# A change to a kernel

A Trainium2 kernel in raw Bass. Each change is traced through the code before it is run; then its result is given, and at the end why.

## The kernel

This version passes the check below. Parts that the changes do not touch are left out, as marked.

~~~python
import numpy as np
def kernel_body(
    nc, x, side, cond_t, null_kv, mask, g_in, null_bias, wq, wkv, wo, router_t,
    w1, b1, w2, b2, wt_t, wg_t, moe_gate, moe_up, moe_down, sw_gate, sw_up, sw_down,
    gate_w_t, gate_b, expert_w_t, expert_b, g_out, out,
):
    from contextlib import ExitStack
    import concourse.bass as bass
    from concourse import mybir
    F32 = mybir.dt.float32
    BF16 = mybir.dt.bfloat16
    F16 = mybir.dt.float16
    I32 = mybir.dt.int32
# ... lines 14 to 16 left out
    AXX = mybir.AxisListType.X
    P = 128
    B, S, D = 16, 256, 256
    KD = D // P
    NB = S // P
    T = B * S
    NC = T // P
    H, DH = 16, 64
    INNER = H * DH
    NPAIR = H // 2
    W0, W1C = 1 + P, 1 + S
    SW = W0 + W1C
    EPS = 1e-5
    BIG = float(2.0 ** 100)
    QL = S // 4
    KEY0 = S - QL
    LW = QL + 1
    NTW = B // 2
    E0, FF = 8, 1024
    NF = FF // P
# ... lines 37 to 45 left out
    E2 = 8
    RT = 3
# ... lines 48 to 51 left out
    with ctx:
        def sb(name, shape, dt=F32):
            return ctx.enter_context(nc.sbuf_tensor(name, shape, dt))
        def sem(name):
            return ctx.enter_context(nc.semaphore(name))
        psum = ctx.enter_context(nc.psum_tensor("psum", [P, 8, 512], F32))
        bank = [psum[:, k, :] for k in range(8)]
        tokens = sb("tokens", [P, NC, D])
        big_w = sb("big_w", [P, E0 * KD * FF])
        arena = sb("arena", [P, 23216])
# ... lines 62 to 64 left out
            def take(self, *shape, rows=P):
                n = int(np.prod(shape))
                ap = self.base[0:rows, self.at:self.at + n]
                self.at += n
                assert self.at <= self.base.shape[1], self.at
                if len(shape) == 2:
                    ap = ap.rearrange("p (a b) -> p a b", b=shape[1])
                if len(shape) == 3:
                    ap = ap.rearrange("p (a b c) -> p a b c", b=shape[1], c=shape[2])
                return ap
        ident = sb("ident", [P, P])
        ones = sb("ones", [P, P])
        before = sb("before", [P, P])
# ... lines 78 to 81 left out
        ones_bf = sb("ones_bf", [P, P], BF16)
# ... lines 83 to 87 left out
        nb_bc = sb("nb_bc", [P, H])
# ... lines 89 to 96 left out
        A = Arena(arena)
# ... lines 98 to 106 left out
        L = Arena(arena)
        L.at = A.at
        bias = A.take(H, SW)
# ... lines 110 to 117 left out
        NSIM, NPR, NPN, NPT = 4, 2, 4, 4
# ... lines 119 to 128 left out
        bias_l = L.take(NPAIR, LW)
# ... lines 130 to 134 left out
        q_l = L.take(NPAIR, P)
        k_l = L.take(2, LW)
# ... lines 137 to 139 left out
        pt_l = [L.take(NPAIR * P) for _ in range(2)]
# ... lines 141 to 273 left out
        Y.at = max(G.at, E0 * NF * D + Z.at)
# ... lines 275 to 296 left out
        X = Arena(big_w)
        X.at = V.at
        y_null = units[:, :, :].rearrange("p a b -> p (a b)")[:, 0:2 * D].bitcast(F32).rearrange("p (a d) -> p a d", a=2)
        ew_s = X.take(KD, E2, D)
        EBW = E2 * D // P
        eb_rows = X.take(E2 * D // 2).bitcast(BF16)
# ... lines 303 to 306 left out
        gb_bc = X.take(E2)
        NU = NC // 2
        N = Arena(arena)
        p_s = N.take(NC, D)
# ... lines 311 to 316 left out
        N.at = NC * D
# ... lines 318 to 320 left out
        c_mid = [N.take(M1) for _ in range(RT)]
        c_midt = [N.take(M1) for _ in range(RT)]
        c_y = [N.take(D) for _ in range(RT)]
        N.at = NC * D
        yk = [N.take(2 * NB, D) for _ in range(RT)]
        z_s = [N.take(NB, D) for _ in range(RT)]
        z_t = [N.take(KD, S) for _ in range(RT)]
# ... lines 328 to 344 stand in the diff
        gnm = Q.take(NC)
        gex = Q.take(NC, E1)
# ... lines 347 to 368 left out
        leak = [Q.take(S) for _ in range(NSH)]
        gu = [Q.take(2 * S) for _ in range(NSH)]
        mid = [[Q.take(S) for _ in range(NSH)] for _ in range(2)]
        token2_i = sb("token2_i", [P, NC], I32)
# ... lines 373 to 385 stand in the diff
        ld_w = sem("ld_w")
        ld_bias = sem("ld_bias")
# ... lines 388 to 392 left out
        ld_v = sem("ld_v")
        const = sem("const")
        gconst = sem("gconst")
        early = sem("early")
# ... lines 397 to 405 stand in the diff
        xnorm = sem("xnorm")
        x_ps = sem("x_ps")
# ... lines 408 to 433 left out
        h_st = [sem(f"h_st{k}") for k in range(4)]
# ... lines 435 to 456 left out
        y_st = [sem(f"y_st{k}") for k in range(2)]
# ... lines 458 to 481 left out
        c_yc = sem("c_yc")
        d_z1 = sem("d_z1")
# ... lines 484 to 490 stand in the diff
        d_exp = sem("d_exp")
        d_ok = sem("d_ok")
        d_e = sem("d_e")
        d_ge = sem("d_ge")
        d_r1 = sem("d_r1")
        d_res = sem("d_res")
        d_all = sem("d_all")
# ... lines 498 to 503 left out
        d_got = [sem(f"d_got{k}") for k in range(3)]
        d_st = [sem(f"d_st{k}") for k in range(3)]
# ... lines 506 to 515 stand in the diff
            eng.sem_inc(held)
        NSETUP = 8
# ... lines 518 to 525 left out
        def more_gates(eng):
            eng.wait_ge(d_all, 1)
            return eng.value_load(many_i[0:1, 0:1], min_val=0, max_val=1) == 1
        eb_in = sem("eb_in")
        eb_ok = sem("eb_ok")
        eb_set = sem("eb_set")
        NEB = 3
# ... lines 533 to 539 stand in the diff
        def unit(v):
            c = 4 * v if v < NU // 2 else 4 * (v - NU // 2) + 1
            return slice(c, c + NB + 1, NB), (c, c + NB)
        NULL_UNITS = {11: (0, 1), 12: (2, 3), 13: (4, 5), 14: (6, 7)}
# ... lines 544 to 551 stand in the diff
                eng.tensor_tensor(leak[q], gu[q][:, 0:S], leak[q], ALU.subtract).then_inc(a_lkd, 1)
                hold(eng, a_lkd, 2 * b + q + 1)
                eng.tensor_tensor(mid[u][q], leak[q], gu[q][:, S:], ALU.mult).then_inc(a_md, 1)
        @block.sync
        def _(sp):
            for s in h_st + y_st:
# ... lines 558 to 564 stand in the diff
                    sp.dma_start(x2[:, cs, :], xr[:, cs, :]).then_inc(ld_x2[u], 16)
            def load_shared():
# ... lines 567 to 571 left out
                ):
                    sp.dma_start(dst, src).then_inc(ld_v, 16)
            sp.dma_start(mask_u8, mask).then_inc(ld_mask, 16)
            for t in range(2):
                sp.dma_start(x_l[t * QL:(t + 1) * QL, :, :], late_x[t, KEY0:S, :, :]).then_inc(ld_x[0], 16)
            for dst, src in (
                (gin[:, :], g_in), (wkv_r, wkv.rearrange("(k p) n -> p k n", p=P)),
                (wq_s, wq.rearrange("(k p) n -> p k n", p=P)), (nb_bc[:, :], null_bias.partition_broadcast(P)),
                (nk_col[0:DH, :], null_kv[0:1, :].rearrange("a d -> d a")),
                (nk_col[DH:P, :], null_kv[0:1, :].rearrange("a d -> d a")),
                (nv_col[0:DH, :], null_kv[1:2, :].rearrange("a d -> d a")),
                (nv_col[DH:P, :], null_kv[1:2, :].rearrange("a d -> d a")),
                (gout[:, :], g_out), (router[:, :, :], router_t.rearrange("(k p) e -> p k e", p=P)),
            ):
                sp.dma_start(dst, src).then_inc(ld_w, 16)
            general = branch(sp)
            with sp.If(general):
                sp.wait_ge(ld_x[0], 32)
                for k in range(4):
                    n = NC // 4
                    sp.dma_start(tokens[:, k * n:(k + 1) * n, :], xr[:, k * n:(k + 1) * n, :]).then_inc(ld_x[k], 16)
                sp.dma_start(null_v[0:1, :], null_kv[1:2, :]).then_inc(ld_bias, 16)
                sp.dma_start(bias[:, :, 1:W0], side[:, 0:P, 0:P].rearrange("h q k -> q h k")).then_inc(ld_bias, 16)
                sp.dma_start(bias[:, :, W0 + 1:SW], side[:, P:S, :].rearrange("h q k -> q h k")).then_inc(ld_bias, 16)
# ... lines 596 to 599 left out
                with sp.Fori(0, NC // 4) as r:
                    for u in range(4):
                        sp.wait_ge(hnorm, 4 * r + u + 1)
                        sp.dma_start(h_dram[bass.ds((4 * r + u) * P, P), :], h_n[u]).then_inc(h_st[u], 16)
                load_x()
# ... lines 605 to 611 stand in the diff
                sp.dma_start(wo_s, wo.rearrange("(j p) n -> p j n", p=P)).then_inc(ld_wo, 16)
                sp.dma_start(big_w[:, :], w1).then_inc(ld_w1, 16)
                sp.wait_ge(hnorm, NTW + 1)
                sp.dma_start(h_late[0:1, :], h_l[0:1, NTW, :]).then_inc(l_hs, 16)
                sp.dma_start(h_late[1:, :].rearrange("(c p) d -> p c d", p=P), h_l[:, 0:NTW, :]).then_inc(l_hs, 16)
                sp.wait_ge(l_ht, (NTW + 2) // 2)
                sp.wait_ge(l_hs, 32)
# ... lines 619 to 627 left out
            outr = out.rearrange("(c p) d -> p c d", p=P)
# ... lines 629 to 631 left out
            def store_tiles(tiles, rows, late):
                def store_tile(i, u):
                    sp.wait_ge(dn_ev, i + 1 + 2)
                    sp.dma_start(rows[bass.ds(i * P, P), :], y_s[u]).then_inc(y_st[u], 16)
# ... lines 636 to 662 left out
            sp.wait_ge(ld_v, 16 * NLD2)
# ... lines 664 to 666 left out
            ):
                sp.dma_start(dst, src).then_inc(eb_in if dst is eb_f else ld_v, 16)
            sp.wait_ge(eb_ok, 7)
            for n in range(NEB):
                sp.dma_start(eb_rows[n:n + 1, :].rearrange("a (p k) -> a p k", k=EBW), eb_part[n]).then_inc(eb_set, 16)
            with sp.Fori(0, TILES2 // RT) as r:
# ... lines 673 to 690 stand in the diff
        @block.gpsimd
        def _(pool):
            pool.memset(ident[:, :], 0.0).then_inc(const, 1)
            pool.memset(ones[:, :], 1.0).then_inc(const, 1)
            pool.memset(ones_bf[:, :], 1.0).then_inc(const, 1)
# ... lines 696 to 719 left out
            with pool.If(general):
                pool.sem_inc(normed, NPR)
# ... lines 722 to 729 left out
                pool.wait_ge(ld_bias, 48)
                for c0 in (1, W0 + 1 + P):
                    pool.affine_select(out=bias[:, :, c0:c0 + P], in_=bias[:, :, c0:c0 + P], compare_op=ALU.is_ge, fill=-BIG,
                                       base=0, pattern=[[0, H], [-1, P]], channel_multiplier=1).then_inc(gconst, 1)
                pool.wait_ge(gsetup, NGSETUP)
                pool.sem_inc(gconst, 1)
                with pool.Fori(0, B) as b:
# ... lines 737 to 743 stand in the diff
                        pool.wait_ge(gconst, 1)
                    rows = bias_l[t * QL:(t + 1) * QL, :, 0:QL]
                    pool.affine_select(out=rows, in_=rows, compare_op=ALU.is_ge, fill=-BIG, base=0,
                                       pattern=[[0, NPAIR], [-1, QL]], channel_multiplier=1).then_inc(gconst, 1)
# ... lines 748 to 750 left out
                for t in range(2):
                    pool.iota(seq_i[t * QL:(t + 1) * QL, :], [[2 * KEY0, NTW]], base=(t + 1) * KEY0, channel_multiplier=0).then_inc(slots, 1)
                pool.wait_ge(slots, 3)
                pool.iota(row_i[:, :], [[KEY0, B]], base=-CAPACITY, channel_multiplier=1).then_inc(slots, 1)
                pool.wait_ge(gsetup, 5)
                for t in range(2):
                    pool.tensor_copy(bias_p[t][:, :, QL], bias_l[:, :, QL]).then_inc(slots, 1)
                pool.wait_ge(slots, 6)
                def masked_bias(c, first):
                    for t in range(2):
                        if not first:
                            hold(pool, l_sub, 2 * c - 1 + t)
                        pool.tensor_tensor(bias_p[t][:, :, 0:QL], bias_l[:, :, 0:QL],
                                           pen_l[:, bass.ds(2 * c + t, 1), :].broadcast_to([P, NPAIR, QL]), ALU.add).then_inc(l_bp, 1)
# ... lines 765 to 767 left out
            def gather_rows(dst, rows, idx, done):
                pool.indirect_dma_start(dst, None, rows, bass.IndirectOffsetOnAxis(ap=idx, axis=0)).then_inc(done, 16)
# ... lines 770 to 824 left out
        def _(pe):
            pe.sem_inc(g_ps, 2)
            b_s, b_t, b_pv, b_a, b_b = bank[0:2], bank[2:4], bank[4:6], bank[6], bank[7]
            def project_x(b, first):
# ... lines 829 to 841 left out
                for j in range(4):
                    bk = (b_a, b_b)[j % 2]
# ... lines 844 to 866 left out
            def qk(b, s):
                g, bk = b * H + s, b_s[s % 2]
                half = slice(DH * (s % 2), DH * (s % 2) + DH)
# ... lines 870 to 879 left out
            def turn(b, s):
                g, bk = b * H + s, b_t[s % 2]
# ... lines 882 to 934 left out
            def project_late_kv(c):
                pe.wait_ge(x_ev, c + 1)
                for k in range(KD):
                    pe.matmul(bank[7][:, 2 * P:3 * P], wk_s[:, k, :], xt_l[:, k, :], start=k == 0, stop=k == KD - 1)
                for t in range(2):
                    for k in range(KD):
                        mm = pe.matmul(bank[7][0:QL, 3 * P + t * DH:3 * P + (t + 1) * DH], xt_l[:, k, t * QL:(t + 1) * QL],
                                       wv_s[:, k, :], start=k == 0, stop=k == KD - 1)
                mm.then_inc(k_ps, 1)
            def project_late_q(c):
                for j in range(NPAIR):
                    for k in range(KD):
                        mm = pe.matmul(bank[j // 4][:, (j % 4) * P:(j % 4 + 1) * P], wq_s[:, k, j * P:(j + 1) * P], xt_l[:, k, :],
                                       start=k == 0, stop=k == KD - 1)
# ... lines 949 to 961 stand in the diff
                    mm = pe.transpose(bank[4 + j // 4][0:LW, (j % 4) * P:(j % 4 + 1) * P], ex_l[t][:, j, :], ident[:, :])
                mm.then_inc(l_t, 1)
# ... lines 964 to 970 stand in the diff
                    mm = pe.matmul(bk[:, 0:D], lhs(j), wo_s[:, j, :], start=j == 0, stop=j == NPAIR - 1)
                mm.then_inc(o_ps, 1)
            def attend_late(c, first, last):
# ... lines 974 to 981 left out
                if not last:
                    pe.wait_ge(v_ev, c + 1)
                    turn_late_x(c + 1)
                pe.wait_ge(l_sub, 2 * c + 1)
# ... lines 986 to 995 stand in the diff
                if not last:
                    if not first:
# ... lines 998 to 1048 left out
            def numbers(cells, n):
                assert E0 == E1 == E2
                return nc.values_load_multi_w_load_instructions(
                    cells, engines=[mybir.EngineType.PE], min_val=0, max_val=E0 - 1,
                    skip_runtime_bounds_check_because="a place among 8, or how many of 7 comparisons hold")[1]
# ... lines 1054 to 1203 left out
            def shared_down(b, u):
                pe.wait_ge(a_md, 2 * b + 2)
                if not isinstance(b, int) or b > 0:
                    pe.wait_ge(a_dc, b)
                for n in range(NB):
                    for q in range(NSH):
                        mm = pe.matmul(bank[6][:, n * D:(n + 1) * D], mid[u][q][:, n * P:(n + 1) * P], md_s[:, E1 + q, :],
                                       start=q == 0, stop=q == NSH - 1)
                mm.then_inc(a_d, 1)
            def shared(b, alone=False):
                for q in range(NSH):
                    shared_up(b, q, b == 0)
                if not alone:
                    shared_down(b - 1, (b - 1) % 2)
# ... lines 1218 to 1285 left out
            def choice_step(i, u, turn_no, e_down, e_up):
                static = isinstance(i, int)
# ... lines 1288 to 1308 left out
            def turn_z(b, u):
                pe.wait_ge(d_z, b + 1)
                if not isinstance(b, int) or b > 0:
                    pe.wait_ge(d_ztc, 2 * b)
                for k in range(KD):
                    for n in range(NB):
                        mm = pe.transpose(bank[0][:, k * S + n * P:k * S + (n + 1) * P], z_s[u][:, n, k * P:(k + 1) * P], ident[:, :])
                mm.then_inc(d_zt, 1)
# ... lines 1317 to 1370 stand in the diff
                    for n in range(NB):
                        o = bank[2 + e % 2][:, n * D:(n + 1) * D]
                        for k in range(KD):
                            pe.matmul(o, z_t[0][:, k, n * P:(n + 1) * P], ew_s[:, k, e, :], start=k == 0, stop=False)
                        mm = pe.matmul(o, ones_bf[:, :], eb_rows[:, e * D:(e + 1) * D], start=False, stop=True)
                    mm.then_inc(d_e, 1)
# ... lines 1377 to 1381 left out
        def _(act):
            act.sem_inc(t_eva, 1)
            b_a, b_b = bank[6], bank[7]
            def copies(b):
                act.wait_ge(x_ps, b + 1)
                act.copy(xn_t[:, :, 1:1 + S], b_a.rearrange("p (k t) -> p k t", k=KD)).then_inc(x_ev, 1)
                act.wait_ge(k_ps, b + 1)
                act.copy(k_t[:, 1:1 + S], b_b[:, 0:S]).then_inc(k_ev, 1)
                for j in range(4):
                    act.wait_ge(q_ps, 4 * b + j + 1)
                    act.copy(q_t[:, 2 * j:2 * j + 2, :], (b_a, b_b)[j % 2].rearrange("p (a t) -> p a t", a=2)).then_inc(q_ev, 1)
            def attend(b, more):
                for s in range(H):
# ... lines 1395 to 1397 left out
                    for n, (c0, c1) in enumerate(((0, W0), (W0, SW))):
                        a = act.activation(pr[:, s % NPR, c0:c1], sim[:, s % NSIM, c0:c1], ACT.Exp,
                                           bias=nmax[:, s % NSIM, n:n + 1], scale=-1.0,
# ... lines 1401 to 1490 left out
            def relu_half(j):
                e = act.value_load(tile_e[0:1, bass.ds(j, 1)], min_val=0, max_val=E0 - 1)
                hold(act, t_ps, j + 1)
                for f in range(NF // 2):
                    a = act.activation(act_t[:, f, :], bank[3][:, f * P:(f + 1) * P], ACT.Relu,
                                       bias=b1_s[:, bass.ds(e * NF + f, 1)])
# ... lines 1497 to 1514 left out
            def copy_shared(b):
                act.wait_ge(a_d, b + 1)
                act.copy(p_s[:, unit(b)[0], :], bank[6].rearrange("p (n d) -> p n d", n=NB)).then_inc(a_dc, 1)
# ... lines 1518 to 1525 left out
            def shared(b, alone=False):
                for q in range(NSH):
                    copy_up(b, q)
                if not alone:
                    copy_shared(b - 1)
# ... lines 1531 to 1543 left out
            act.copy(iota_rep, iota_f[:, :].unsqueeze(2).broadcast_to([P, P, NTC])).then_inc(rep_ok, 1)
            act.wait_ge(lsub, 2)
            act.activation(gex, gex, ACT.Exp, scale=0.5).then_inc(lexp, 1)
# ... lines 1547 to 1549 left out
            def choice_step(i, u, turn_no):
                static = isinstance(i, int)
                if not static or i < TILES2:
                    act.wait_ge(c_g, i + 1)
                    act.copy(c_gt[u], bank[0][:, 0:D].rearrange("p (k t) -> p k t", k=KD)).then_inc(c_gc, 1)
                if not static or 4 <= i:
# ... lines 1556 to 1559 left out
                    act.copy(c_y[w], bank[5][:, 0:D]).then_inc(c_yc, 1)
                if not static or 1 <= i < TILES2 + 1:
                    v = (u - 1) % RT
                    act.wait_ge(c_up, i)
                    act.copy(c_leak[v], bank[2 + v][:, 0:M1]).then_inc(c_lk, 1)
            for i in range(3 * RT):
                choice_step(i, i % RT, i // RT)
            with act.Fori(3, TILES2 // RT) as r:
                for u in range(RT):
# ... lines 1569 to 1624 stand in the diff
        @block.vector
        def _(dve):
            dve.sem_inc(dn_ev, 2)
            dve.sem_inc(t_evd, 1)
# ... lines 1629 to 1631 left out
            dve.tensor_reduce(early_f[:, :], mv[:, :, 0:KEY0], mybir.AxisListType.XY, ALU.max).then_inc(early, 1)
            dve.wait_ge(early, 1)
            dve.tensor_copy(early_i[:, :], early_f[:, :]).then_inc(early, 1)
            def scale_weights():
# ... lines 1636 to 1639 left out
                for k in range(KD):
                    dve.tensor_scalar(wq_s[:, k, :], wq_s[:, k, :], gin[:, k:k + 1], DH ** -0.5, ALU.mult, ALU.mult).then_inc(setup, 1)
# ... lines 1642 to 1644 left out
                    dve.tensor_scalar(wv_s[:, k, :], wkv_r[:, k, DH:], gin[:, k:k + 1], None, ALU.mult).then_inc(setup, 1)
# ... lines 1646 to 1728 left out
            def attend_late(c, first, last):
                at = [0]
# ... lines 1731 to 1765 left out
            def late_attention():
# ... lines 1767 to 1771 left out
                for c in range(NTW):
                    st = dve.bn_aggr(mv_l[:, c, :], st_l[:, c, :])
# ... lines 1774 to 1780 stand in the diff
                dve.tensor_scalar(pen_l, pen_u8.rearrange("p (b k) -> p b k", b=B), BIG, -BIG, ALU.mult, ALU.add).then_inc(gsetup, 1)
                dve.wait_ge(xsd, 1)
                dve.reciprocal(rstd_l[:, 0:NTW], rstd_l[:, 0:NTW]).then_inc(gch0, 1)
# ... lines 1784 to 1787 left out
                dve.wait_ge(gsetup, 5)
# ... lines 1789 to 1802 left out
                dve.reciprocal(rstd_l, rstd_l).then_inc(gch0, 1)
                dve.wait_ge(gch0, end + 2)
                for c in range(NTW + 1):
                    dve.tensor_scalar(h_l[:, c, :], o_l[:, c, :], mv_l[:, c, 0:1], rstd_l[:, c:c + 1], ALU.subtract, ALU.mult).then_inc(hnorm, 1)
            steps = [0]
            def link(ins):
                steps[0] += 1
                ins.then_inc(dch, 1)
# ... lines 1811 to 1815 left out
            def general_routing():
# ... lines 1817 to 1834 left out
                def search():
                    half = NC // 2
                    b5 = [P, half, NCAND, E0]
                    larger = cmp_s[:, 0:NCAND * E0 * NC].rearrange("p (c k e) -> p c k e", c=NC, k=NCAND)
                    def step(r):
                        at = [0]
                        def chain(ins):
# ... lines 1842 to 1932 left out
            def late_routing():
                b9, b8 = [P, NTW + 1, E0], [P, NTW, E0]
                rows = psum[:, 0:2, :].rearrange("p a f -> p (a f)")
# ... lines 1936 to 2256 left out
            def choice_step(i, u):
                static = isinstance(i, int)
# ... lines 2259 to 2274 left out
            def sum_choices(b, u, turn_no):
# ... lines 2276 to 2280 left out
                for k in range(2):
                    if k:
                        hold(dve, d_z1, b + 1)
                    for n in range(NB):
                        base = z_s[u][:, n, :] if k else p_s[:, bass.ds(b * NB + n, 1), :].rearrange("p a d -> p (a d)")
                        m = dve.scalar_tensor_tensor(z_s[u][:, n, :], yk[u][:, 2 * n + k, :], w_k[:, k, bass.ds(b * NB + n, 1)], base,
                                                     ALU.mult, ALU.add)
                        if n == NB - 1:
# ... lines 2289 to 2341 stand in the diff
                                             ).then_inc(d_res if c else d_r1, 1)
                    yield
# ... lines 2344 to 2365 stand in the diff
                for u in range(RT):
# ... lines 2367 to 2374 stand in the diff
                    if e == 0 and not first:
                        hold(dve, d_st[0], 16 * b + 16 * len(range(0, B, RT)))
                    if e:
                        hold(dve, f_r, E2 * b + e)
                    for n in range(NB):
                        base = res[0][:, n, :] if e else x2[:, bass.ds(b * NB + n, 1), :].rearrange("p a d -> p (a d)")
                        m = dve.scalar_tensor_tensor(res[0][:, n, :], ge[e % 2][:, n, :], gate[:, bass.ds(b, 1), e], base, ALU.mult, ALU.add)
                    m.then_inc(f_r, 1)
                hold(dve, f_r, E2 * b + E2)
                dve.sem_inc(d_res, 1)
# ... lines 2385 to 2390 stand in the diff
def kernel(**inputs):
# ... lines 2392 to 2430 left out
~~~

## The check

Each version is built for the chip and then run in the instruction-level simulator with its race detector on. The run must end, and the outputs must be finite and agree with the reference within bounds. A version can fail by a data race, a semaphore race, a deadlock, NaN or inf, wrong values, a read of memory that it has not written, or a refusal by the build. The simulator fills memory that was never written with NaN and refuses most reads of bytes that still belong to an earlier tile. The race detector takes semaphore waits and drains, with what follows from them, as order. Queue order serves between TensorE's matmuls and transposes, except in the row-tile case below; on another engine it does not order a compute instruction's write after an earlier compute instruction's read, whatever the distance. It also counts as data races, when nothing orders them, two engines on one PSUM bank and 32-partition quadrant, reads included; two matmuls from different row tiles of one tiling mode into one bank and quadrant; and two Pool instructions in which different Q7 cores both read or both write the same 16 partitions, the cores being counted from each operand's start partition. A wait on an engine's compute instruction covers its earlier compute instructions. Most reads of SBUF or PSUM bytes last written under another tensor's name are refused, padding included.

## Change 1, to the kernel above

~~~diff
--- before.py
+++ after.py
@@ -328,17 +328,20 @@
         ge = [N.take(NB, D) for _ in range(2)]
         res = [N.take(NB, D) for _ in range(RT)]
         pooled = N.take(KD)
-        flog = N.take(E2)
-        ftop = N.take(8)
-        fnm = N.take(1)
-        fkeep = N.take(E2)
-        fex = N.take(E2)
-        fsum = N.take(1)
-        fgate = N.take(E2)
+        flog = [N.take(E2) for _ in range(RT)]
+        ftop = [N.take(8) for _ in range(RT)]
+        fdiff = [N.take(1) for _ in range(RT)]
+        gsort = [N.take(2) for _ in range(RT)]
+        gb_half = N.take(E2)
+        flogs = N.take(B, E2)
         gate = N.take(B, E2)
-        gsort = [N.take(8) for _ in range(RT)]
-        fcnt = N.take(1)
-        feq = N.take(1)
+        flower = N.take(B, E2)
+        feq1 = N.take(B, E2)
+        feq2 = N.take(B, E2)
+        fmax1 = N.take(B)
+        fmax2 = N.take(B)
+        fcnt1 = N.take(B)
+        fcnt2 = N.take(B)
         fmany = N.take(1)
         Q = Arena(arena[:, E0 * NF * D:])
         glog = Q.take(NC, E1)
@@ -373,13 +376,13 @@
         pos_k_i = sb("pos_k_i", [P, NC, 2], I32)
         hi_k_i = Q.take(2 * NC).bitcast(I32).rearrange("p (c k) -> p c k", k=2)
         tile_e2, row_tok2 = tile_e, row_tok
-        d_top = sb("d_top", [P, 8], mybir.dt.uint32)
-        d_ids = [sb(f"d_ids{k}", [P, 8], I32) for k in range(RT)]
+        d_top = [sb(f"d_top{k}", [P, 8], mybir.dt.uint32) for k in range(RT)]
         many_i = sb("many_i", [P, 1], I32)
         h_dram = nc.dram_tensor("h_sorted_from", [T, D], F32, kind="Internal").ap()
         h_late = nc.dram_tensor("h_late", [1 + B * QL, D], F32, kind="Internal").ap()
         y_late = nc.dram_tensor("y_late", [TILES_L * P, D], F32, kind="Internal").ap()
         x1_dram = nc.dram_tensor("x1", [T, D], F32, kind="Internal").ap()
+        z_kept = nc.dram_tensor("z_kept", [B, P, KD * S], F32, kind="Internal").ap()
         y2_dram = nc.dram_tensor("y2_sorted", [TILES2 * P, D], F32, kind="Internal").ap()
         y_dram = nc.dram_tensor("y_sorted", [TILES * P, D], F32, kind="Internal").ap()
         ld_x = [sem(f"ld_x{k}") for k in range(4)]
@@ -397,9 +400,6 @@
         gsetup = sem("gsetup")
         gch0 = sem("gch0")
         slots = sem("slots")
-        l_hs = sem("l_hs")
-        l_bp = sem("l_bp")
-        l_pen = sem("l_pen")
         setup = sem("setup")
         xvar = sem("xvar")
         xsd = sem("xsd")
@@ -484,7 +484,10 @@
         d_z = sem("d_z")
         d_zt = sem("d_zt")
         d_ztc = sem("d_ztc")
-        d_keep = sem("d_keep")
+        d_keep = [sem(f"d_keep{k}") for k in range(RT)]
+        d_back = sem("d_back")
+        d_log = sem("d_log")
+        d_gt = sem("d_gt")
         d_lg = sem("d_lg")
         d_ch = sem("d_ch")
         d_sub = sem("d_sub")
@@ -506,10 +509,9 @@
         held = sem("held")
         rep_ok = sem("rep_ok")
         ld_vg = sem("ld_vg")
-        null_got = sem("null_got")
-        nch = sem("nch")
         l_sub, l_e, l_p, l_t, l_tc, l_pv = simmed, exped, normed, turned, pt_ev, pv
         l_ac, l_oc, l_ht, l_htc, l_lg, late_qk = at_ev, o_ev, h_ps, h_ev, lg_ps, scores
+        l_hs, l_bp, l_pen, null_got = h_st
         lt_ps, lt_ev, l_in, l_out, l_rows, l_beat, l_won, l_rep = cpart, csum, tie_in, tie_ps, recip, at_done, last_ps, v_ps
         def hold(eng, s, value):
             eng.wait_ge(s, value)
@@ -533,7 +535,6 @@
         NLD2 = 6
         NLDG = 5
         NLD3 = 3
-        NCH = 10
         block = ctx.enter_context(nc.Block())
         SH_X, SH_T, SH_G = 4, 10, 12
         SH_L = 6
@@ -544,8 +545,6 @@
         UNIT_CHUNKS = [c for v in range(NU) for c in unit(v)[1]]
         def up_bank(b):
             return 4 if isinstance(b, int) and b >= SH_G else 1
-        def late_shared(s):
-            return range(SH_G, SH_G + 2) if s == 0 else range(SH_G + 1 + s, min(SH_G + 2 + s, B))
         def shared_products(eng, b, u):
             for q in range(NSH):
                 hold(eng, a_lk, 3 * (2 * b + q + 1))
@@ -558,7 +557,7 @@
                 sp.sem_inc(s, 16)
             xr = x.rearrange("(c p) d -> p c d", p=P)
             late_x = x.rearrange("(c t s) d -> t s c d", t=2, s=S)
-            late_side = side.rearrange("(j t) q k -> t q j k", t=2)
+            late_side = side.rearrange("(m t u) q k -> t u q m k", t=2, u=2)
             def load_x():
                 for u in range(4):
                     cs = slice(u * NC // 4, (u + 1) * NC // 4)
@@ -605,7 +604,8 @@
             with sp.Else():
                 for t in range(2):
                     rows = slice(t * QL, (t + 1) * QL)
-                    sp.dma_start(bias_l[rows, :, 0:QL], late_side[t, KEY0:S, :, KEY0:S]).then_inc(ld_bias, 16)
+                    for u in range(2):
+                        sp.dma_start(bias_l[rows, u * NPAIR // 2:(u + 1) * NPAIR // 2, 0:QL], late_side[t, u, KEY0:S, :, KEY0:S]).then_inc(ld_bias, 16)
                     sp.dma_start(v_l[QL:LW, t, :], null_kv[1:2, :]).then_inc(ld_bias, 16)
                 sp.dma_start(pen_u8.rearrange("p (b k) -> p b k", b=B),
                              mask.rearrange("a (b s) -> (a b) s", s=S)[:, KEY0:S].partition_broadcast(P)).then_inc(l_pen, 16)
@@ -673,18 +673,20 @@
                 for u in range(RT):
                     sp.wait_ge(c_yc, RT * r + u + 1)
                     sp.dma_start(y2_dram[bass.ds((RT * r + u) * P, P), :], c_y[u]).then_inc(c_st[u], 16)
-            def store_sequence(b, u):
-                sp.wait_ge(d_res, b + 1)
-                sp.dma_start(outr[:, bass.ds(b * NB, NB), :], res[u]).then_inc(d_st[u], 16)
-            with sp.Fori(0, B // RT) as r:
-                for u in range(RT):
-                    store_sequence(RT * r + u, u)
-            for b in range(B - B % RT, B):
-                store_sequence(b, b % RT)
+            for b in range(B + 2):
+                if b < B:
+                    sp.wait_ge(d_ztc, 2 * b + 2)
+                    sp.dma_start(z_kept[b], z_t[b % RT].rearrange("p k t -> p (k t)")).then_inc(d_keep[b % RT], 16)
+                if b >= 2:
+                    sp.wait_ge(d_res, b - 1)
+                    sp.dma_start(outr[:, (b - 2) * NB:(b - 1) * NB, :], res[(b - 2) % RT]).then_inc(d_st[(b - 2) % RT], 16)
             for u in range(RT):
                 sp.wait_ge(d_st[u], 16 * len(range(u, B, RT)))
+                sp.wait_ge(d_keep[u], 16 * len(range(u, B, RT)))
             with sp.If(more_gates(sp)):
                 with sp.Fori(0, B) as b:
+                    hold(sp, d_e, 2 * B + E2 * b)
+                    sp.dma_start(z_t[0].rearrange("p k t -> p (k t)"), z_kept[bass.ds(b, 1)].rearrange("a p d -> p (a d)")).then_inc(d_back, 16)
                     sp.wait_ge(d_res, B + b + 1)
                     sp.dma_start(outr[:, bass.ds(b * NB, NB), :], res[0]).then_inc(d_st[0], 16)
                 sp.wait_ge(d_st[0], 16 * (len(range(0, B, RT)) + B))
@@ -737,7 +739,7 @@
                     for s in range(H):
                         norm_head(b, s)
             with pool.Else():
-                pool.wait_ge(ld_bias, 64)
+                pool.wait_ge(ld_bias, 96)
                 pool.wait_ge(const, NCONST)
                 for t in range(2):
                     if t:
@@ -949,13 +951,11 @@
                     if j % 4 == 3:
                         mm.then_inc(q_ps, 1)
             def late_scores(c, t):
-                for a in range(2):
-                    bk = bank[2 * t + a]
-                    for j in range(4):
-                        for u in range(2):
-                            half = slice(u * DH, (u + 1) * DH)
-                            mm = pe.matmul(bk[half, j * LW:(j + 1) * LW], q_l[half, 4 * a + j, t * QL:(t + 1) * QL],
-                                           k_l[half, t, :], start=True, stop=True)
+                for j in range(NPAIR):
+                    for u in range(2):
+                        half, m, to = slice(u * DH, (u + 1) * DH), j // 2, slice(j % 2 * QL, (j % 2 + 1) * QL)
+                        mm = pe.matmul(bank[2 * t + u][to, m * LW:(m + 1) * LW], q_l[half, j, t * QL:(t + 1) * QL],
+                                       k_l[half, t, :], start=True, stop=True)
                 mm.then_inc(late_qk, 1)
             def turn_late(t):
                 for j in range(NPAIR):
@@ -964,7 +964,7 @@
             def weigh_late(t):
                 for u in range(2):
                     mm = pe.matmul(bank[6][u * DH:(u + 1) * DH, :].rearrange("p (j q) -> p j q", q=QL), v_l[0:LW, t, :],
-                                   pt_l[t][0:LW, :].rearrange("p (j u q) -> p j u q", u=2, q=QL)[:, :, u, :], start=True, stop=True)
+                                   pt_l[t][0:LW, u * NPAIR * QL:(u + 1) * NPAIR * QL].rearrange("p (j q) -> p j q", q=QL), start=True, stop=True)
                 mm.then_inc(l_pv, 1)
             def project_late_o(bk, lhs):
                 for j in range(NPAIR):
@@ -986,10 +986,10 @@
                 if not first:
                     pe.wait_ge(l_ac, 2 * c)
                     project_late_o(bank[0], lambda j: at_l[:, j, :])
+                if not last:
+                    project_late_kv(c + 1)
                 pe.wait_ge(l_p, 2 * c + 1)
                 turn_late(0)
-                if not last:
-                    project_late_kv(c + 1)
                 pe.wait_ge(l_tc, 2 * c + 1)
                 pe.wait_ge(v_ev, c + 1)
                 weigh_late(0)
@@ -1317,54 +1317,57 @@
             def gate_logits(b):
                 pe.wait_ge(d_ztc, 2 * b + 2)
                 if not isinstance(b, int) or b > 0:
-                    pe.wait_ge(d_ok, b)
+                    pe.wait_ge(d_log, b)
                 for k in range(KD):
                     mm = pe.matmul(bank[1][:, 0:E2], pooled[:, k:k + 1].broadcast_to([P, P]), gw_s[:, k, :],
                                    start=k == 0, stop=k == KD - 1)
                 mm.then_inc(d_lg, 1)
+            def gated_bias(b, choice, e):
+                if not isinstance(b, int) or b > 0:
+                    pe.wait_ge(d_ge, 2 * b - 1 + choice)
+                pe.matmul(bank[2 + choice].rearrange("p (n d) -> p n d", n=NB), ones_bf[:, :],
+                          eb_rows[:, bass.ds(e * D, D)].unsqueeze(1).broadcast_to([P, NB, D]), start=True, stop=False)
             def gated(b, u, choice, n, e):
-                if n == 0 and (not isinstance(b, int) or b > 0):
-                    pe.wait_ge(d_ge, 2 * b - 1 + choice)
                 o = bank[2 + choice][:, n * D:(n + 1) * D]
                 for k in range(KD):
-                    pe.matmul(o, z_t[u][:, k, n * P:(n + 1) * P], ew_s[:, k, bass.ds(e, 1), :].rearrange("p a d -> p (a d)"),
-                              start=k == 0, stop=False)
-                mm = pe.matmul(o, ones_bf[:, :], eb_rows[:, bass.ds(e * D, D)], start=False, stop=True)
+                    mm = pe.matmul(o, z_t[u][:, k, n * P:(n + 1) * P], ew_s[:, k, bass.ds(e, 1), :].rearrange("p a d -> p (a d)"),
+                                   start=False, stop=n == NB - 1 and k == KD - 1)
                 if n == NB - 1:
                     mm.then_inc(d_e, 1)
             def experts_of(b, u):
                 hold(pe, d_ok, b + 1)
-                return numbers(d_ids[u][0:1, 0:2], 2)
+                return numbers(d_top[u][0:1, 0:2].bitcast(I32), 2)
             def gated_step(b, u):
                 static = isinstance(b, int)
                 front, back, v = not static or b < B, not static or b >= 2, (u - 2) % RT
                 if back:
                     ids = experts_of(b - 2, v)
+                    gated_bias(b - 2, 0, ids[0])
                     gated(b - 2, v, 0, 0, ids[0])
                 if front:
                     turn_z(b, u)
                 if back:
                     gated(b - 2, v, 0, 1, ids[0])
+                    gated_bias(b - 2, 1, ids[1])
+                    for n in range(NB):
+                        gated(b - 2, v, 1, n, ids[1])
                 if front:
                     gate_logits(b)
-                if back:
-                    for n in range(NB):
-                        gated(b - 2, v, 1, n, ids[1])
             pe.wait_ge(c_yc, TILES2)
             pe.wait_ge(ld_v, 16 * (NLD2 + NLD3))
             pe.wait_ge(eb_set, 16 * NEB)
+            for s in range(SH_G, NU):
+                shared(s, alone=s == SH_G)
+            shared_down(NU - 1, (NU - 1) % 2)
             for b in range(RT):
-                for s in late_shared(b):
-                    shared(s, alone=s == SH_G)
                 gated_step(b, b)
-            shared_down(B - 1, (B - 1) % 2)
             with pe.Fori(1, B // RT) as r:
                 for u in range(RT):
                     gated_step(RT * r + u, u)
             for b in range(B - B % RT, B + 2):
                 gated_step(b, b % RT)
             def every_expert(b, first):
-                pe.wait_ge(d_keep, B + b + 1)
+                pe.wait_ge(d_back, 16 * b + 16)
                 for e in range(E2):
                     if not first or e >= 2:
                         pe.wait_ge(d_ge, 2 * B + E2 * b + e - 1)
@@ -1569,56 +1572,50 @@
                     choice_step(RT * r + u, u, r)
             for i in range(TILES2, TILES2 + 4):
                 choice_step(i, i % RT, i // RT)
-            def copy_z(b, u):
+            def copy_z(b, u, turn_no):
+                if not isinstance(b, int) or b >= RT:
+                    hold(act, d_keep[u], 16 * turn_no)
                 act.wait_ge(d_zt, b + 1)
                 for k in range(KD):
                     act.activation(z_t[u][:, k, :], bank[0][:, k * S:(k + 1) * S], ACT.Copy,
                                    accum_out=pooled[:, k:k + 1]).then_inc(d_ztc, 1)
-            def gates(b):
+            def gates(b, u):
                 act.wait_ge(d_sub, b + 1)
-                act.activation(fex, flog, ACT.Exp, bias=fnm[:, 0:1]).then_inc(d_exp, 1)
+                act.activation(fdiff[u], ftop[u][:, 1:2], ACT.Tanh, bias=ftop[u][:, 0:1], scale=-1.0)
+                act.copy(flogs[:, bass.ds(b, 1), :].rearrange("p a e -> p (a e)"), flog[u]).then_inc(d_exp, 1)
             def gelu(b, c):
                 act.wait_ge(d_e, 2 * b + c + 1)
                 if not isinstance(b, int) or b > 0:
                     act.wait_ge(d_r1 if c == 0 else d_res, b)
                 act.activation(ge[c].rearrange("p n d -> p (n d)"), bank[2 + c], ACT.Gelu).then_inc(d_ge, 1)
-            def keep_z(b, u):
-                act.wait_ge(d_ztc, 2 * b + 2)
-                act.copy(p_s[:, bass.ds(b * NB, NB), :], z_t[u]).then_inc(d_keep, 1)
-            def gated_step(b, u):
+            def gated_step(b, u, turn_no):
                 static = isinstance(b, int)
-                front, back = not static or b < B, not static or b >= 2
-                if front:
-                    copy_z(b, u)
-                if back:
-                    gelu(b - 2, 0)
-                if front:
-                    gates(b)
-                if back:
-                    gelu(b - 2, 1)
-                if front:
-                    keep_z(b, u)
+                if not static or 1 <= b < B + 1:
+                    gates(b - 1, (u - 1) % RT)
+                if not static or b < B:
+                    copy_z(b, u, turn_no)
+                if not static or b >= 2:
+                    for c in range(2):
+                        gelu(b - 2, c)
+            for s in range(SH_G, NU):
+                shared(s, alone=s == SH_G)
+            copy_shared(NU - 1)
             for b in range(RT):
-                for s in late_shared(b):
-                    shared(s, alone=s == SH_G)
-                gated_step(b, b)
-            copy_shared(B - 1)
+                gated_step(b, b, 0)
             with act.Fori(1, B // RT) as r:
                 for u in range(RT):
-                    gated_step(RT * r + u, u)
+                    gated_step(RT * r + u, u, r)
             for b in range(B - B % RT, B + 2):
-                gated_step(b, b % RT)
+                gated_step(b, b % RT, b // RT)
             def every_expert(b, first):
-                if not first:
-                    act.wait_ge(d_e, 2 * B + E2 * b)
-                act.copy(z_t[0], p_s[:, bass.ds(b * NB, NB), :]).then_inc(d_keep, 1)
                 for e in range(E2):
                     act.wait_ge(d_e, 2 * B + E2 * b + e + 1)
                     if not first or e >= 2:
                         act.wait_ge(f_r, E2 * b + e - 1)
                     act.activation(ge[e % 2].rearrange("p n d -> p (n d)"), bank[2 + e % 2], ACT.Gelu).then_inc(d_ge, 1)
             with act.If(more_gates(act)):
-                act.wait_ge(d_keep, B)
+                act.wait_ge(d_ch, 11)
+                act.activation(flower, flower, ACT.Exp, scale=2.0).then_inc(d_exp, 1)
                 every_expert(0, True)
                 with act.Fori(1, B) as b:
                     every_expert(b, False)
@@ -1774,7 +1771,8 @@
                 st.then_inc(xvar, 1)
                 scale_weights()
                 for t in range(2):
-                    dve.tensor_copy(bias_l[t * DH:(t + 1) * DH, :, QL], nb_bc[t * DH:(t + 1) * DH, t:H:2]).then_inc(gsetup, 1)
+                    dve.tensor_copy(bias_l[t * DH:(t + 1) * DH, :, QL].rearrange("p (u m) -> p u m", u=2),
+                                    nb_bc[t * DH:(t + 1) * DH, :].rearrange("p (m t u) -> p t u m", t=2, u=2)[:, t, :, :]).then_inc(gsetup, 1)
                 dve.tensor_copy(k_l[:, :, QL], nk_col[:, 0:1].broadcast_to([P, 2])).then_inc(gsetup, 1)
                 dve.tensor_scalar(at_null, ones[:, :], nv_col[:, 0:1], None, ALU.mult).then_inc(gsetup, 1)
                 dve.wait_ge(l_pen, 16)
@@ -2289,53 +2287,26 @@
                             m.then_inc(d_z if k else d_z1, 1)
                         yield
             def gates(b, u):
-                at = [0]
-                def glink(ins):
-                    at[0] += 1
-                    ins.then_inc(d_ch, 1)
-                def gwait():
-                    hold(dve, d_ch, 1 + NCH * b + at[0])
                 hold(dve, d_lg, b + 1)
-                glink(dve.scalar_tensor_tensor(flog, bank[1][:, 0:E2], 1.0 / S, gb_bc, ALU.mult, ALU.add))
+                dve.scalar_tensor_tensor(flog[u], bank[1][:, 0:E2], 0.5 / S, gb_half, ALU.mult, ALU.add).then_inc(d_log, 1)
                 yield
-                gwait()
-                glink(dve.max(ftop, flog))
+                hold(dve, d_log, b + 1)
+                dve.max(ftop[u], flog[u]).then_inc(d_sub, 1)
                 yield
-                gwait()
-                dve.tensor_scalar(fnm, ftop[:, 0:1], -1.0, None, ALU.mult).then_inc(d_sub, 1)
-                dve.tensor_scalar(fkeep, flog, ftop[:, 1:2], None, ALU.is_ge)
-                dve.tensor_tensor(feq, ftop[:, 0:1], ftop[:, 1:2], ALU.is_equal)
-                glink(dve.max_index(d_top[:, :], ftop, flog))
+                hold(dve, d_sub, b + 1)
+                dve.max_index(d_top[u][:, :], ftop[u], flog[u]).then_inc(d_ok, 1)
                 yield
-                gwait()
-                dve.tensor_copy(d_ids[u][:, :], d_top[:, :])
-                glink(dve.tensor_reduce(fcnt, fkeep, AXX, ALU.add))
-                yield
-                gwait()
-                glink(dve.tensor_tensor(fcnt, fcnt, feq, ALU.add))
                 hold(dve, d_exp, b + 1)
-                glink(dve.tensor_tensor(fex, fex, fkeep, ALU.mult))
-                yield
-                gwait()
-                glink(dve.tensor_tensor(fmany, fmany, fcnt, ALU.max))
-                glink(dve.tensor_reduce(fsum, fex, AXX, ALU.add))
-                yield
-                gwait()
-                glink(dve.reciprocal(fsum, fsum))
-                yield
-                gwait()
-                glink(dve.tensor_scalar(fgate, fex, fsum[:, 0:1], None, ALU.mult))
-                yield
-                gwait()
-                dve.tensor_copy(gate[:, bass.ds(b, 1), :].rearrange("p a e -> p (a e)"), fgate)
-                dve.max(gsort[u], fgate).then_inc(d_ok, 1)
-                assert at[0] == NCH, at[0]
+                dve.tensor_scalar(gsort[u][:, 0:1], fdiff[u], 0.5, 0.5, ALU.mult, ALU.add)
+                dve.tensor_scalar(gsort[u][:, 1:2], fdiff[u], -0.5, 0.5, ALU.mult, ALU.add).then_inc(d_gt, 1)
             def weigh(b, u, turn_no):
                 row = x2[:, bass.ds(b * NB, NB), :]
                 for c in range(2):
                     hold(dve, d_ge, 2 * b + c + 1)
                     if c == 0 and (not isinstance(b, int) or b >= RT):
                         hold(dve, d_st[u], 16 * turn_no)
+                    if c == 0:
+                        hold(dve, d_gt, b + 1)
                     if c:
                         hold(dve, d_r1, b + 1)
                     dve.scalar_tensor_tensor(res[u], ge[c], gsort[u][:, c:c + 1], res[u] if c else row, ALU.mult, ALU.add
@@ -2344,22 +2315,39 @@
             def gated_step(b, u, turn_no):
                 static, v = isinstance(b, int), (u - 2) % RT
                 sums = sum_choices(b + 1, (u + 1) % RT, turn_no + (u + 1) // RT) if not static or b + 1 < B else iter(())
-                chain = gates(b, u) if not static or b < B else iter(())
+                chain = gates(b - 1, (u - 1) % RT) if not static or 1 <= b < B + 1 else iter(())
                 outs = weigh(b - 2, v, turn_no - (u < 2)) if not static or b >= 2 else iter(())
-                for first, then, times in ((chain, sums, 4), (chain, outs, 1), (chain, chain, 9), (outs, outs, 2), (sums, sums, 4)):
+                for first, then, times in ((chain, sums, 3), (sums, chain, 1), (outs, outs, 2), (sums, sums, 1)):
                     for _ in range(times):
                         next(first, None)
                         next(then, None)
+            at = [0]
+            def glink(ins):
+                at[0] += 1
+                ins.then_inc(d_ch, 1)
+                dve.wait_ge(d_ch, at[0])
+            be = [P, B, E2]
+            def look_for_ties():
+                dve.wait_ge(d_exp, B)
+                glink(dve.tensor_reduce(fmax1, flogs, AXX, ALU.max))
+                glink(dve.tensor_tensor(feq1, flogs, fmax1.unsqueeze(2).broadcast_to(be), ALU.is_equal))
+                glink(dve.scalar_tensor_tensor(flower, feq1, -BIG, flogs, ALU.mult, ALU.add))
+                dve.tensor_reduce(fcnt1, feq1, AXX, ALU.add)
+                glink(dve.tensor_reduce(fmax2, flower, AXX, ALU.max))
+                glink(dve.tensor_tensor(feq2, flower, fmax2.unsqueeze(2).broadcast_to(be), ALU.is_equal))
+                glink(dve.tensor_reduce(fcnt2, feq2, AXX, ALU.add))
+                glink(dve.tensor_tensor(fcnt2, fcnt1, fcnt2, ALU.add))
+                glink(dve.tensor_reduce(fmany, fcnt2, AXX, ALU.max))
+                dve.tensor_scalar(many_i[:, :], fmany, 2.0, None, ALU.is_gt).then_inc(d_all, 1)
+            dve.wait_ge(ld_v, 16 * (NLD2 + NLD3))
             dve.wait_ge(a_md, NSH * SH_G)
-            dve.memset(fmany, 0.0).then_inc(d_ch, 1)
-            dve.wait_ge(d_ch, 1)
-            dve.wait_ge(ld_v, 16 * (NLD2 + NLD3))
-            for b in range(RT):
-                for s in late_shared(b):
-                    shared_products(dve, s, s % 2)
-                if b == 0:
+            dve.tensor_scalar(gb_half, gb_bc, 0.5, None, ALU.mult)
+            for s in range(SH_G, NU):
+                shared_products(dve, s, s % 2)
+                if s == NU - 2:
                     for _ in sum_choices(0, 0, 0):
                         pass
+            for b in range(RT):
                 gated_step(b, b, 0)
             dve.wait_ge(a_dc, NU)
             with dve.Fori(1, B // RT) as r:
@@ -2367,8 +2355,8 @@
                     gated_step(RT * r + u, u, r)
             for b in range(B - B % RT, B + 2):
                 gated_step(b, b % RT, b // RT)
-            dve.wait_ge(d_ch, 1 + NCH * B)
-            dve.tensor_scalar(many_i[:, :], fmany, 2.0, None, ALU.is_gt).then_inc(d_all, 1)
+                if b == B:
+                    look_for_ties()
             def every_expert(b, first):
                 for e in range(E2):
                     hold(dve, d_ge, 2 * B + E2 * b + e + 1)
@@ -2385,6 +2373,14 @@
             with dve.If(more_gates(dve)):
                 for u in range(RT):
                     dve.wait_ge(d_st[u], 16 * len(range(u, B, RT)))
+                glink(dve.scalar_tensor_tensor(feq2, fcnt1.unsqueeze(2).broadcast_to(be), 1.5, feq2, ALU.is_lt, ALU.mult))
+                glink(dve.tensor_tensor(feq1, feq1, feq2, ALU.add))
+                glink(dve.tensor_tensor(flower, flogs, fmax1.unsqueeze(2).broadcast_to(be), ALU.subtract))
+                dve.wait_ge(d_exp, B + 1)
+                glink(dve.tensor_tensor(gate, flower, feq1, ALU.mult))
+                glink(dve.tensor_reduce(fmax2, gate, AXX, ALU.add))
+                glink(dve.reciprocal(fmax2, fmax2))
+                glink(dve.tensor_tensor(gate, gate, fmax2.unsqueeze(2).broadcast_to(be), ALU.mult))
                 every_expert(0, True)
                 with dve.Fori(1, B) as b:
                     every_expert(b, False)
~~~

### Trace

1. The hunks in order.
- Arena names: `flog`, `ftop`, `fdiff`, `gsort` become RT copies. `flogs`, `flower`, `feq1/2`, `fmax1/2`, `fcnt1/2`, `gb_half` are added.
- `d_top` becomes three tiles and `d_ids` goes; DRAM `z_kept` [16,128,512] is added.
- Semaphores: `l_hs`, `l_bp`, `l_pen` lose their own allocation, as do `null_got` and `nch`. `d_keep` becomes a list; `d_back`, `d_log`, `d_gt` are new. The alias `l_hs, l_bp, l_pen, null_got = h_st` is added.
- `NCH` and `late_shared` go.
- `late_side` is split by (m t u); the late bias DMAs become two per t.
- The sync store loop is unrolled and also stores z to `z_kept`; the fallback reloads `z_t[0]`.
- Pool waits `ld_bias` 96 in place of 64.
- PE: `late_scores`, `weigh_late` and the place of `project_late_kv` change; `gated_bias` puts one 512-column bias matmul first; the shared tail moves ahead.
- ACT: Tanh replaces Exp in the gates, `keep_z` goes, and `copy_z` holds on `d_keep`.
- DVE: the null-bias copy is permuted, the gate chain shortened, and `look_for_ties` added, with a batch softmax in the fallback.

2. Arena and `d_top`. The growth is 7 arrays of at most 128 fp32 and some [16] ones, a few KiB inside existing arenas whose `take` asserts. The exact position `N.at` is in left-out lines, so the sum cannot be formed. `d_top[u][0:1, 0:2].bitcast(I32)` is uint32 to int32, of equal size.

3. The semaphore alias. `h_st = [sem(f"h_st{k}") for k in range(4)]`, so `l_hs` is h_st[0], `l_bp` h_st[1], `l_pen` h_st[2] and `null_got` h_st[3]. What values do they start from? The sync body opens with `for s in h_st + y_st:` followed by `sp.sem_inc(s, 16)`. It stands before any branch, so all four hold 16 on both paths. Before the change `l_pen` was its own semaphore, starting at 0.

4. Is that offset taken up by the waits of the late path? In `late_attention`, DVE runs `dve.wait_ge(l_pen, 16)` and then `dve.tensor_scalar(pen_l, pen_u8.rearrange(...), BIG, -BIG, ...)`. The writer is the sync DMA in `sp.Else()` that ends `.then_inc(l_pen, 16)`. The value runs 0, then 16 at the opening `sem_inc`, then 32 when the mask rows land. The wait for 16 is met by the opening increment. Both the DMA line and the wait are printed unchanged; 32 would be needed.

5. Does another wait order that DMA before the read? On DVE, before this line, stand the statistics of `x_l` and `scale_weights()`, whose inputs arrive on `ld_x` and `ld_w`. Those DMAs were issued before the pen DMA, and the Trainium skill's DMA page says that completion is not FIFO per issuing engine and that only the full count of the DMA's own semaphore shows its data landed. An earlier DMA's count says nothing about a later one. The two lines before the wait copy `nb_bc` and `nk_col`, also from `ld_w`. `ld_bias` counts other DMAs. The printed lines give no edge, so the DMA write of `pen_u8` and the DVE read are unordered: a data race in SBUF.

6. Could the run take the other branch and miss it? The general path uses h_st as before: prefill 16, +16 per store. `general` appears to follow from `early_f`, the maximum of the mask over `0:KEY0`. The inputs are not printed, but the change to `late_side` and the late matmuls is work on the late path, which would be dead code otherwise. The late path is taken as the one run.

7. The siblings. For `l_hs`, two DMAs into `h_late` add 16 each, and `sp.wait_ge(l_hs, 32)` is now met at 16 + 16, by either DMA or a mixture, so rows of `h_late` can be unwritten when used. That is also a wait different increments can meet, but it comes after the attention. For `l_bp`, `masked_bias` adds 1 per half; its waiting lines are left out, but a small count would be met by the prefill. `null_got` waits are left out too. Pool's alias partner shows the contrast: `normed` is prefilled by `pool.sem_inc(normed, NPR)` inside `pool.If(general)`, so `l_p` starts at 0 on the late path.

8. Late bias. Sync now starts per t two bias DMAs and one `v_l` DMA: 2 x 3 x 16 = 96, matching `pool.wait_ge(ld_bias, 96)`. The head is 4m + 2t + u; slot u * 4 + m holds it, and `nb_bc` is permuted "(m t u) -> p t u m", the same order.

9. `late_scores`. For j = 0..7, u picks row tile 64u and bank 2t+u; the column half is j % 2 and the block j // 2. Row tile 0 writes bank 2t and row tile 1 bank 2t+1, so different row tiles never share a bank. Row (j % 2) is t' in head 4m + 2t' + u with j = 2m + t', matching bias rows t'. In `weigh_late`, `pt_l` columns u*512 to u*512+512 fit transposes stored in slot order u*4+m, two 64-row heads each: (2m + t')*64 columns. The order agrees.

10. `gated_bias`. The first matmul has `start=True` over 512 columns of bank 2+choice, clearing and writing the whole bank; later ones use `start=False`, so they accumulate. For b = 0 no `d_ge` wait is used; `d_ge` 2b-1+choice covers the previous Gelu read. This closes.

11. Gates. With logits halved, tanh((l1-l2)/2) = 2*sigmoid-1, so 0.5*tanh + 0.5 is the top gate. `flog` is written under `d_log`, `ftop` under `d_sub`; ACT waits `d_sub` b+1. `d_gt` b+1 precedes `weigh`. `look_for_ties` makes 8 glinks before its final op: max, eq1, lower, max2, eq2, cnt2, sum, many. The fallback adds three: 11, equal to `act.wait_ge(d_ch, 11)`.

12. Sync tail. `z_kept` stores wait `d_ztc` 2b+2, and ACT holds `d_keep[u]` 16*turn_no before overwriting `z_t[u]`; for b = 3 that is 16. This closes.

13. Weighing: the `pen_u8` race is early in the late path and lies in the wait itself. An unwritten read is possible if DVE arrives before the data, and the `l_hs` wait is a later semaphore fault. The forecast is a data race on `pen_u8`, met first.

Verdict before the run: it fails with a data race (chance of passing: 6 in 100).

### Result

The version failed with a data race.

~~~text
RaceCondition: Single-core race (core 0)
READ(arena) without proper synchronization with prior op WRITE(arena) that updates h_st2 to 32, but this READ only waited on h_st2 >= 16. The prior op is SDMA packets on HWDGE queue of SP (qSPDynamicHW) engines 0,1,2,3,4,5,6,7,8,9,10,11,12,13,14,15 (#19 on engine 0).
Prior Instruction I-155 :  SP DMACopy out=[dt.uint8@arena_set+76396:[[92864, 128], [64, 16], [1, 64]]] in=[dt.uint8@mask_set+192:[[0, 128], [256, 16], [1, 64]]] queue=qSPDynamicHW mode=Copy oob_is_err=True cce_op=AluOpType.bypass single_packet=False ant_dge_precooked=True  update:S[h_st2]+=16
Current Instruction I-8747 : DVE TensorScalarPtr wait:S[h_st2]>=16 out=[dt.float32@arena_set+19355:[[23216, 128], [1, 1024]]] in=[dt.uint8@arena_set+76396:[[92864, 128], [1, 1024]], 1267650600228229400000000000000, -1267650600228229400000000000000] op0=AluOpType.mult reverse0=False op1=AluOpType.add reverse1=False apply_transpose=False is_tensor_scalar_addr=False is_scalar_tensor_tensor=False is_tensor_tensor_scan=False negate_second_output=False  update:S[gsetup]++1
~~~

## Trying a fix

Steps 3 to 5 found it: `h_st2` is `l_pen`, I-155 is the mask DMA raising it to 32, and I-8747 is the `pen_l` read waiting for 16. The prefill must be confined to the general path; all four aliases then start at zero on the late path.

~~~diff
--- before.py
+++ after.py
@@ -554,5 +554,5 @@
         @block.sync
         def _(sp):
-            for s in h_st + y_st:
+            for s in y_st:
                 sp.sem_inc(s, 16)
             xr = x.rearrange("(c p) d -> p c d", p=P)
@@ -586,4 +586,6 @@
             general = branch(sp)
             with sp.If(general):
+                for s in h_st:
+                    sp.sem_inc(s, 16)
                 sp.wait_ge(ld_x[0], 32)
                 for k in range(4):
~~~

On the late path `l_pen` goes from 0 to 16 only when the mask rows land, and `l_hs` reaches 32 only after both stores; `l_bp` and `null_got` start at 0 too. The general path keeps its 16 before its first store, and no semaphore is added. The risk is a left-out late wait that counts on the prefill, a left-out use of `null_got` on the general path, or a hidden fault in the moved gate or attention steps. Chance of passing: 82 in 100.

The patched version passed the check.

The pass confirms that the late waits hold with `h_st` starting at zero (it was not run on a chip). The patch cures the fault, adds no wait and gives up nothing of the change. Moving the prefill is one cure and not the only one, as "must" above has it: a wait for 32 on `l_pen` would order that read too. The same two hunks also restore the `l_hs` count, which no run tested alone. The run took the late path, so the prefill moved into `with sp.If(general):` is not proven by it, nor is any left-out use of `null_got` there.

## Why change 1 failed

The rule is that a count of the semaphore that a DMA raises proves its data landed only when that DMA's full increment is needed to reach it. It comes from the semaphore arithmetic and the Trainium skill's DMA page. Before the change `l_pen = sem("l_pen")` protected these lines, since it started at zero. A chip can be harmed too, since DVE may read stale mask bytes (not run).

The trace in hindsight. The forecast was right. Steps 3, 4 and 5 decide it, and the race on that DMA confirms step 6's inference that the late path runs.

Step 1 is false in "`fdiff`, `gsort` become RT copies": `fdiff` is new, and `gsort` already was a list of RT, its width falling from 8 to 2. Step 2 is false in "7 arrays of at most 128 fp32": besides the [16] ones six names are new, of which `flogs`, `flower`, `feq1`, `feq2` hold B*E2 = 128 and `fdiff` and `gb_half` are small. It is false too in that the position of `N.at` is left out: `N.at = NC * D` and every take from `yk` on are printed, and the takes end at 17668 of the arena's 23216 words.

Step 7's `l_hs` fault, 16 + 16 meeting 32, is real by the code, though no run reported it. Step 7 touches left-out lines and says so for `l_bp` and `null_got`. Step 5 counts two lines before the wait where three stand: `at_null` reads `nv_col`, also from `ld_w`. Step 11's "The fallback adds three" holds only up to ACT's wait: the fallback makes seven glinks, the last four after `dve.wait_ge(d_exp, B + 1)`.

To carry over. When a change makes one semaphore serve under a second name, list every increment that the shared semaphore receives on each path where the new name is used, prefills included, and recount each wait of either name with all of them.
